# A change to a kernel

A Trainium2 kernel in raw Bass. Each change is traced through the code before it is run; then its result is given, and at the end why.

## The inputs

From the reference program:

~~~python
kernel_name = 'mk_xattn_ffn_d1_seqx_r8_d5d75f'
~~~

The reference program's inputs, by name, type and shape:

~~~text
x: float32 [8, 56, 128]
ctx_1024: float32 [8, 1500, 128]
L0_xattn_Wq: float32 [128, 1024]
L0_xattn_Wk: float32 [128, 1024]
L0_xattn_Wv: float32 [128, 1024]
L0_xattn_Wo: float32 [1024, 128]
L0_ffn_phi_w: float32 [2048, 128]
L0_ffn_phi_b: float32 [2048]
L0_ffn_expert_w: float32 [64, 128, 128]
L0_ffn_expert_b: float32 [64, 128]
~~~

## The kernel

This version passes the check below. Parts that the changes do not touch are left out, as marked.

~~~python
from contextlib import ExitStack
import concourse.bass as bass
from concourse import mybir
F32 = mybir.dt.float32
F32R = mybir.dt.float32r
ALU = mybir.AluOpType
ACT = mybir.ActivationFunctionType
AX = mybir.AxisListType
def xattn_softmoe_kernel(
    nc: bass.Bass,
    x: bass.AP,
    ctx_1024: bass.AP,
# ... lines 13 to 21 left out
):
    B, T, D = x.shape
    M = ctx_1024.shape[1]
    INNER = Wq.shape[1]
    DH = 64
    HEADS = INNER // DH
    ROWS = HEADS * T
    NT = ROWS // 128
    NC = 12
    CK = M // NC
    KB = 3
# ... lines 33 to 35 left out
    PT = 2 * T
# ... lines 37 to 39 left out
    N_EXP, _, H = expert_w.shape
    SLOTS = phi_w.shape[0]
    P_SLOT = SLOTS // N_EXP
    NS = SLOTS // 128
    EPT = 128 // P_SLOT
    NQ = TOK // PT
    LC = SLOTS // 512
    BW = 256
    BR = SLOTS // BW
    assert ROWS == NT * 128 and NT == 7 and M == NC * CK and KW <= 512 and D == 128
    GROUPS = ((0, 2), (2, 5), (5, 7))
    NG = len(GROUPS)
    NP = 5
    PLACES = ((0, 1, 2, 3, 4, 0, 1), (3, 4, 0, 1, 2, 3, 4))
    def wait(eng, sem, value):
        if isinstance(value, int) and value <= 0:
            return
        eng.wait_ge(sem, value)
    with ExitStack() as ctx:
        def sem(name):
            return ctx.enter_context(nc.semaphore(name))
        def sb(name, shape, dt=F32):
            return ctx.enter_context(nc.sbuf_tensor(name, shape, dt))
# ... lines 63 to 65 left out
        misc = ctx.enter_context(nc.psum_tensor("misc", [128, 2, 512], F32))
        ident = sb("ident", [128, 128])
        zero = sb("zero", [128, 1])
        neghalf = sb("neghalf", [128, NQ])
        x_sb = sb("x_sb", [PT, NQ, D])
        b_hl = sb("b_hl", [128, BW], F32R)
        pick = sb("pick", [128, BR], F32R)
# ... lines 73 to 79 stand in the diff
        lnrs = sb("lnrs", [PT, NQ])
        place = [(nc.sbuf_base + 63) // 64 * 64]
        def at(name, shape, dt, address):
            return nc.alloc_sbuf_tensor_at(name, shape, dt, offset=address)
        def nbytes(shape):
            n = 4
            for d in shape[1:]:
                n *= d
            return n
        def take(name, shape, dt=F32):
            address = place[0]
            place[0] += (nbytes(shape) + 31) // 32 * 32
            return at(name, shape, dt, address), address
# ... lines 93 to 95 left out
        prob0, prob_at = take("prob0", [128, M])
        prob = [prob0, take("prob1", [128, M])[0]]
        ctx_nh0, n0_at = take("ctx_nh0", [CK, NC, D], F32R)
        ctx_nl0, _ = take("ctx_nl0", [CK, NC, D], F32R)
        ctx_nh1, n1_at = take("ctx_nh1", [CK, NC, D], F32R)
        ctx_nl1, _ = take("ctx_nl1", [CK, NC, D], F32R)
        ctx_th1, t1_at = take("ctx_th1", [D, M], F32R)
        ctx_tl1, _ = take("ctx_tl1", [D, M], F32R)
        qk_h1, _ = take("qk_h1", [D, HEADS, T], F32R)
        qk_l1, _ = take("qk_l1", [D, HEADS, T], F32R)
# ... lines 106 to 117 stand in the diff
        rbc, rbc_at = take("rbc", [128, 384])
        small, _ = take("small", [128, 36])
        bankmax = small[:, 0:2 * KB].rearrange("p (u k) -> p u k", u=2)
        negmax, den, rden = small[:, 6:8], small[:, 8:22], small[:, 22:36]
        half_stat, _ = take("half_stat", [PT, P_SLOT])
# ... lines 123 to 129 stand in the diff
        KB4 = 4096
        wq_sb = at("wq_sb", [D, INNER], F32, pT_h_at)
        wk_sb = at("wk_sb", [D, INNER], F32, pT_h_at + KB4)
        wqT = at("wqT", [128, HEADS // 2, D], F32, pT_h_at + 2 * KB4)
        wkT = at("wkT", [128, HEADS // 2, D], F32, pT_h_at + 3 * KB4)
        xn = at("xn", [PT, NQ, D], F32, pT_h_at + 4 * KB4)
# ... lines 136 to 159 stand in the diff
        xt_var = at("xt_var", [128, NS], F32, rbc_at + 512)
        xt_rs = at("xt_rs", [128, NS], F32, rbc_at + 576)
        xt_nb = at("xt_nb", [128, NS], F32, rbc_at + 640)
# ... lines 163 to 174 left out
        setup_act = sem("setup_act")
        setup_dve = sem("setup_dve")
        ctx0_in = [sem(f"ctx0_in{k}") for k in range(KB)]
# ... lines 178 to 181 left out
        ctxT_hi = sem("ctxT_hi")
        ctxT_lo = sem("ctxT_lo")
# ... lines 184 to 189 stand in the diff
        bmax_dve = sem("bmax_dve")
        negmax_dve = sem("negmax_dve")
        exp_act = sem("exp_act")
        turned_pe = sem("turned_pe")
        pT_hi = sem("pT_hi")
        pT_lo = sem("pT_lo")
        pv_pe = sem("pv_pe")
# ... lines 197 to 205 left out
        phi_in = sem("phi_in")
# ... lines 207 to 213 left out
        phi_cp = sem("phi_cp")
# ... lines 215 to 218 left out
        x2nT_act = sem("x2nT_act")
        logit_pe = sem("logit_pe")
        logit_act = sem("logit_act")
        dmax_dve = sem("dmax_dve")
        cmax_dve = sem("cmax_dve")
        dsub_pool = sem("dsub_pool")
# ... lines 225 to 263 left out
        S0, S1, S2, T0, T1, ACC, M0, M1 = range(8)
# ... lines 265 to 272 left out
        def rounds_of_qk(t):
            return min(4, -(-(-(-128 * (t + 1) // T)) // 4))
# ... lines 275 to 281 left out
        def _(sp):
            sp.dma_start(x_sb[:, :, :], x_v).then_inc(x_in, 16)
            for k in range(KB):
                chunks = slice(CPB * k, CPB * k + CPB)
                sp.dma_start(ctx_raw[:, chunks, :], ctx_v[0][:, chunks, :]).then_inc(ctx0_in[k], 16)
            sp.dma_start(wv_sb[:, :], Wv).then_inc(wvo_in, 16)
            sp.dma_start(wo_sb[:, :, :], Wo.rearrange("(j p) n -> p j n", p=128)).then_inc(wvo_in, 16)
            def load_ctx(b):
                sp.wait_ge(ctxT_pe, KB * b)
                sp.wait_ge(ctx_nat, b)
                sp.dma_start(ctx_raw[:, :, :], ctx_v[b]).then_inc(ctx_in, 16)
            def spread_rden(n, a, grp):
# ... lines 294 to 296 left out
                sp.wait_ge(rden_dve, n)
                sp.dma_start(row.rearrange("(r t) -> r t", t=w), rden[:, a * NT + t0:a * NT + t1]).then_inc(rden_out, 16)
                sp.wait_ge(rden_out, 16 * n)
                wait(sp, oT_dve, n - 1)
                sp.dma_start(rbc[:, 0:128 * w], row.partition_broadcast(128)).then_inc(rbc_in, 16)
            load_ctx(1)
# ... lines 303 to 309 stand in the diff
                spread_rden(NG * b + 1, b % 2, 0)
# ... lines 311 to 317 stand in the diff
                             eb_v[n].partition_broadcast(P_SLOT)).then_inc(eb_in, 16)
            sp.wait_ge(pv_pe, NG * B)
            sp.dma_start(ew[:, :, :], expert_w.rearrange("n d h -> d n h")).then_inc(ew_in, 16)
            for part, (q0, q1) in enumerate(PARTS):
                sp.wait_ge(out_dve, part + 1)
                sp.dma_start(out_v[:, q0:q1, :], out_sb[:, q0:q1, :]).then_inc(stored, 16)
            sp.wait_ge(stored, 16 * len(PARTS))
        @block.gpsimd
        def _(pool):
            gp = nc.gpsimd
            gp.memset(ident[:, :], 0.0).then_inc(zeroed, 1)
            gp.memset(zero[:, :], 0.0).then_inc(zeroed, 1)
            gp.memset(neghalf[:, :], -0.5).then_inc(zeroed, 1)
# ... lines 331 to 335 left out
            gp.tensor_tensor(pick[:, :], ident[:, 0:BR], ident[:, 32:32 + BR], ALU.add).then_inc(pick_ready, 1)
            def split_ctx(b, a, first=False):
# ... lines 338 to 342 left out
                wait(pool, pv_pe, NG * (b - 1))
                gp.tensor_tensor(ctx_nh[a][:, :, :].rearrange("p j d -> p (j d)"),
                                 ctx_raw[:, :, :].rearrange("p j d -> p (j d)"),
                                 zero[0:CK, :].broadcast_to([CK, NC * D]), ALU.add).then_inc(nat_hi, 1)
# ... lines 347 to 361 stand in the diff
                                 ALU.pow).then_inc(ln_rs, 1)
            def by_expert(ap):
                return ap[:, :].rearrange("p (n s) -> p n s", n=N_EXP)
            def dispatch_shift(q):
                pool.wait_ge(dmax_dve, 2 * (q + 1))
                gp.tensor_tensor(by_expert(disp[q]), by_expert(logit[q]),
                                 dmax[q][:, :].unsqueeze(2).broadcast_to([PT, N_EXP, P_SLOT]),
                                 ALU.subtract).then_inc(dsub_pool, 1)
            def dispatch_scale(q):
                pool.wait_ge(drec_dve, q + 1)
                gp.tensor_tensor(by_expert(disp[q]), by_expert(disp[q]),
                                 dsum[q][:, :].unsqueeze(2).broadcast_to([PT, N_EXP, P_SLOT]),
                                 ALU.mult).then_inc(disp_pool, 1)
            def combine_scale(q, end=SLOTS):
# ... lines 376 to 380 left out
            def combine_shift(q, n0=0, n1=N_EXP):
                pool.wait_ge(cmax_dve, q + 1)
                if q == LAST:
                    pool.wait_ge(last_dsub, LC)
                gp.tensor_tensor(by_expert(comb[q])[:, n0:n1, :], by_expert(logit[q])[:, n0:n1, :],
                                 cmax[q][:, :].unsqueeze(1).broadcast_to([PT, n1 - n0, P_SLOT]),
                                 ALU.subtract).then_inc(csub_pool, 1)
# ... lines 388 to 393 left out
            def slot_root(r):
# ... lines 395 to 397 left out
                gp.tensor_scalar(xt_var[:, ks], xt_mv[:, ks, 1], EPS, None, ALU.add).then_inc(var_pool, 1)
                pool.wait_ge(var_pool, r + 1)
                gp.tensor_tensor(xt_rs[:, ks], xt_var[:, ks], neghalf[:, 0:4], ALU.pow).then_inc(rs_pool, 1)
                pool.wait_ge(rs_pool, r + 1)
                gp.tensor_tensor(xt_nb[:, ks], xt_nb[:, ks], xt_rs[:, ks], ALU.mult).then_inc(nb_pool, 1)
# ... lines 403 to 409 stand in the diff
                             ALU.add).then_inc(bias_hi, 1)
            pool.wait_ge(bias_hi, 1)
            gp.tensor_tensor(b_hl[32:64, :], b_raw[32:64, :], b_hl[32:64, :].bitcast(F32),
# ... lines 413 to 430 stand in the diff
            combine_shift(1)
            root(3, 2, 3)
# ... lines 433 to 452 left out
        def _(pe):
            mm = nc.tensor.matmul
            tr = nc.tensor.transpose
            def turn_ctx(b, k, m, first=False):
                if first:
                    pe.wait_ge(ctx0_in[k], 16)
                else:
                    pe.wait_ge(ctx_in, 16 * b)
# ... lines 461 to 471 stand in the diff
                    last = tr(bank(k)[:, 128 * c:128 * c + 128], w[:, 128 * j:128 * j + 128], ident[:, :])
                last.then_inc(setup_pe, 1)
# ... lines 474 to 503 left out
            pe.wait_ge(setup_act, 3)
            head_pairs(wqT, wkT, 0, T1, S0)
            pe.wait_ge(ctxT_lo, 1)
            turn_ctx(0, 2, 1, first=True)
# ... lines 508 to 514 stand in the diff
                hi = qk_h[a][:, :, :].rearrange("p h t -> p (h t)")[:, rows]
                lo = qk_l[a][:, :, :].rearrange("p h t -> p (h t)")[:, rows]
                for k in range(KB):
# ... lines 518 to 521 left out
                    mm(o, lo, ctx_th[a][:, keys], start=False, stop=True).then_inc(scores_pe, 1)
            def turn_probs(g, u, k):
                m = (KB * u + k) % 2
                wait(pe, pT_lo, KB * g + k - 1)
# ... lines 526 to 531 left out
                last.then_inc(turned_pe, 1)
            def context_product(b, grp, chunks, by_bank=False):
# ... lines 534 to 538 left out
                if chunks[0] == 0:
                    if not by_bank:
                        pe.wait_ge(pT_lo, KB * (b * NT + t1))
                    pe.wait_ge(ctx_nat, b + 1)
                    wait(pe, oT_dve, NG * b + grp)
                for j in chunks:
                    if by_bank and j % CPB == 0:
                        pe.wait_ge(pT_lo, KB * (b * NT + t1 - 1) + j // CPB + 1)
# ... lines 547 to 550 left out
                if chunks[-1] == NC - 1:
                    last.then_inc(pv_pe, 1)
# ... lines 553 to 563 left out
            def turn_phi(n, k):
                for c in range(4):
                    last = tr(bank(k)[:, 128 * c:128 * c + 128], phi_sb[:, 4 * n + c, :], ident[:, :])
                last.then_inc(phi_pe, 1)
            def turn_y(q, k):
                pe.wait_ge(y_act, q + 1)
                tr(bank(k)[0:PT, 0:D], yT[:, PT * q:PT * q + PT], ident[:, :]).then_inc(yturn_pe, 1)
# ... lines 571 to 573 left out
            def logits(q, c):
                o = bank(LOGIT_BANKS[q][c])[0:PT, :]
                mm(o, x2nT[:, PT * q:PT * q + PT], phiT[:, 512 * c:512 * c + 512], start=True, stop=False)
                for e in range(512 // BW):
                    row = 512 // BW * c + e
                    last = mm(o[:, BW * e:BW * e + BW], pick[:, row:row + 1].broadcast_to([128, PT]),
                              b_hl[:, :], start=False, stop=(e == 512 // BW - 1))
# ... lines 581 to 589 stand in the diff
                if b in (2, 4, 6) and t == 6:
                    turn_y((b - 2) // 2, M1)
                if b in (3, 5, 7) and t == 1:
                    turn_x2n((b - 3) // 2, M1)
                if b == B - 1 and t == 2:
                    pe.wait_ge(x2nT_act, 3)
                    logits(2, 0)
                if b == B - 1 and t == 3:
                    pe.wait_ge(logit_act, 2 * LC + 1)
# ... lines 599 to 624 stand in the diff
                    pe.wait_ge(phi_cp, LC)
                    pe.wait_ge(bias_lo, 1)
                    pe.wait_ge(pick_ready, 1)
                    logits(i - 1, 0)
                if b in (3, 5) and t == 5:
# ... lines 630 to 636 stand in the diff
                if b == B - 1 and t == 3:
                    pe.wait_ge(logit_act, 2 * LC + 2)
                    logits(2, 3)
# ... lines 640 to 646 stand in the diff
                if a == 0 and b > 0 and t == 5:
                    project(1).then_inc(y_pe, 1)
# ... lines 649 to 658 left out
            def half(b, first=False):
                i, a = b // 2, b % 2
                for t in range(NT):
                    g = b * NT + t
                    before = g > 0
# ... lines 664 to 673 stand in the diff
                        turn_probs(g - 1, u, 1)
# ... lines 675 to 681 stand in the diff
                            turn_weight(wv_sb, 0, ACC)
# ... lines 683 to 694 stand in the diff
                            pe.wait_ge(qk_lo, 3)
                            head_products(wvT, wo_sb, 2, M0)
                            pe.wait_ge(qk_lo, 4)
                            turn_ctx(1, 0, 1)
                        if t == 3:
                            pe.wait_ge(setup_act, 7)
                            head_products(wvT, wo_sb, 1, ACC)
                            pe.wait_ge(setup_dve, 6)
                            turn_ctx(1, 1, 0)
                            pe.wait_ge(ctxT_lo, KB + 1)
                            head_products(wvT, wo_sb, 3, M1)
                        if t == 4:
                            pe.wait_ge(setup_dve, 7)
                            turn_ctx(1, 2, 1)
                            pe.wait_ge(setup_act, 8)
# ... lines 710 to 728 left out
            def turn_comb(q):
                pe.wait_ge(comb_pool, q + 1)
                for r in range(4):
# ... lines 732 to 735 left out
                    elif q == 2:
                        pe.wait_ge(logit_act, 3 * LC + r + 1)
# ... lines 738 to 747 left out
            pe.wait_ge(logit_act, 2 * LC + 3)
            pe.wait_ge(rden_dve, NG * B)
# ... lines 750 to 754 left out
            pe.wait_ge(logit_act, 3 * LC)
            pe.wait_ge(oT_dve, NG * B)
# ... lines 757 to 765 left out
            pe.wait_ge(x2nT_act, NQ)
# ... lines 767 to 824 left out
        def _(act):
            act.dma_start(wq_sb[:, :], Wq).then_inc(wq_in, 16)
            act.dma_start(wk_sb[:, :], Wk).then_inc(wk_in, 16)
            def copy_out(n, dst, k, scale=None):
                act.wait_ge(setup_pe, n)
                if scale:
                    return nc.scalar.mul(dst, blocks4(bank(k)), scale).then_inc(setup_act, 1)
                return nc.scalar.copy(dst, blocks4(bank(k))).then_inc(setup_act, 1)
# ... lines 833 to 845 stand in the diff
                               turned[0:CK, (KB * u + k) % 2, :].rearrange("p (c r) -> p c r", c=CPB)
                               ).then_inc(pT_hi, 1)
            def exp_tile(g, u, a, t):
                act.wait_ge(negmax_dve, g + 1)
                nc.scalar.activation(prob[u][:, :].rearrange("p (k w) -> p k w", k=KB), scores[:, :, 0:KW],
                                     ACT.Exp, bias=negmax[:, u:u + 1],
                                     accum_out=den[:, a * NT + t:a * NT + t + 1]).then_inc(exp_act, 1)
            def copy_y(q):
                act.wait_ge(y_pe, q + 1)
                nc.scalar.copy(yT[:, PT * q:PT * q + PT], misc[:, 1, 0:PT]).then_inc(y_act, 1)
            def copy_last_rbc():
                act.wait_ge(rbc_pe, 1)
                act.wait_ge(oT_dve, NG * B - 1)
                nc.scalar.copy(rbc[:, 0:256], misc[:, 0, 0:256]).then_inc(rbc_act, 1)
            def copy_phi(n, k):
                act.wait_ge(phi_pe, n + 1)
                nc.scalar.copy(phiT[:, 512 * n:512 * n + 512], bank(k)).then_inc(phi_cp, 1)
            def copy_x2nT(q, k):
                act.wait_ge(x2nT_pe, q + 1)
                nc.scalar.copy(x2nT[:, PT * q:PT * q + PT], bank(k)[:, 0:PT]).then_inc(x2nT_act, 1)
            def copy_logits(q, c):
                act.wait_ge(logit_pe, LC * q + c + 1)
# ... lines 868 to 876 left out
            def dispatch_exp(q):
                act.wait_ge(dsub_pool, q + 1)
                nc.scalar.activation(disp[q][:, :], disp[q][:, :], ACT.Exp).then_inc(dexp_act, 1)
            def last_dispatch_exp(c):
                cols = slice(512 * c, 512 * c + 512)
                act.wait_ge(last_dsub, c + 1)
                nc.scalar.activation(disp[LAST][:, cols], disp[LAST][:, cols], ACT.Exp).then_inc(last_dexp, 1)
            def combine_exp(q):
                act.wait_ge(csub_pool, NQ + 1 if q == LAST else q + 1)
# ... lines 886 to 893 stand in the diff
                    combine_exp((b - 5) // 2)
                if b in (3, 5, 7) and t == 1:
                    copy_x2nT((b - 3) // 2, M1)
                if b == B - 1 and t == 2:
                    copy_logits(2, 0)
                if b == B - 1 and t == 3:
# ... lines 900 to 911 stand in the diff
                    copy_logits(2, 1)
                if b == B - 1 and t == 3:
# ... lines 914 to 920 left out
            def half(b, first=False):
                i, a = b // 2, b % 2
                for t in range(NT):
# ... lines 924 to 930 left out
                    if before:
                        hi_probs(g - 1, 1 - u, (t - 1) % NT, 1)
                        hi_probs(g - 1, 1 - u, (t - 1) % NT, 2)
# ... lines 934 to 942 stand in the diff
                        if t == 3:
                            copy_out(14, wvo[:, 1:8:2, :], ACC)
# ... lines 945 to 951 left out
            copy_out(3, wkT[:, 0:4, :], S2)
            hi_ctx(0, 0, 0, 1)
# ... lines 954 to 961 stand in the diff
            G = B * NT
            hi_probs(G - 1, 1, NT - 1, 0)
            hi_probs(G - 1, 1, NT - 1, 1)
            copy_last_rbc()
            hi_probs(G - 1, 1, NT - 1, 2)
# ... lines 967 to 985 left out
            def copy_xtT(r):
                act.wait_ge(xtT_pe, r + 1)
                nc.scalar.copy(xtT[:, 4 * r:4 * r + 4, :], blocks4(bank(RING[r]))).then_inc(xtT_act, 1)
# ... lines 989 to 999 left out
        def _(dve):
# ... lines 1001 to 1020 left out
            def copy_out(n, dst, k, scale=None):
                dve.wait_ge(setup_pe, n)
                if scale:
                    return v.tensor_scalar(dst, blocks4(bank(k)), scale, None, ALU.mult).then_inc(setup_dve, 1)
                return v.tensor_copy(dst, blocks4(bank(k))).then_inc(setup_dve, 1)
            def lo_ctx(b, a, k, m):
                dve.wait_ge(ctxT_hi, KB * b + (k + 1))
# ... lines 1028 to 1035 stand in the diff
                                ALU.subtract).then_inc(qk_lo, 1)
            def row_max(g, u):
                for k in range(KB):
                    dve.wait_ge(scores_pe, KB * g + (k + 1))
# ... lines 1040 to 1044 left out
            def lo_probs(g, u, t, k):
                dve.wait_ge(pT_hi, KB * g + (k + 1))
                dst = slice(CPB * k, CPB * k + CPB)
                place = PLACES[g // NT % 2][t]
                v.tensor_tensor(pT_l[0:CK, place, dst, :],
                                turned[0:CK, (KB * u + k) % 2, :].rearrange("p (c r) -> p c r", c=CPB),
                                pT_h[0:CK, place, dst, :].bitcast(F32), ALU.subtract).then_inc(pT_lo, 1)
            def invert(b, grp):
                t0, t1 = GROUPS[grp]
                tiles = slice(b % 2 * NT + t0, b % 2 * NT + t1)
                dve.wait_ge(exp_act, b * NT + t1)
                v.reciprocal(rden[:, tiles], den[:, tiles]).then_inc(rden_dve, 1)
            def normalise(b, grp):
# ... lines 1058 to 1066 left out
                dve.wait_ge(pv_pe, n)
                if a == 0 and grp == 0:
                    wait(dve, y_pe, b // 2)
# ... lines 1070 to 1072 left out
            def residual(q):
                dve.wait_ge(yturn_pe, q + 1)
                v.tensor_tensor(x_sb[:, q, :], x_sb[:, q, :], misc[0:PT, 1, 0:D], ALU.add).then_inc(x1_dve, 1)
# ... lines 1076 to 1081 left out
            def dispatch_max(q, part):
                dve.wait_ge(logit_act, LC * q + 2 * part + 2)
# ... lines 1084 to 1086 left out
            def combine_max_part(q, part):
                dve.wait_ge(logit_act, LC * (q + 1))
# ... lines 1089 to 1094 left out
            def combine_max(q):
                dve.wait_ge(logit_act, LC * (q + 1))
                v.tensor_reduce(cmax[q][:, :], by_slot(logit[q][:, :]), AX.X, ALU.max).then_inc(cmax_dve, 1)
            def dispatch_sum(q, part):
                dve.wait_ge(dexp_act, q + 1)
                half_n = slice(N_EXP // 2 * part, N_EXP // 2 * part + N_EXP // 2)
                v.tensor_reduce(dsum[q][:, half_n], by_expert(disp[q][:, :])[:, half_n, :], AX.X,
                                ALU.add).then_inc(dsum_dve, 1)
# ... lines 1103 to 1115 left out
            def combine_sum(q):
                dve.wait_ge(cexp_act, q + 1)
                v.tensor_reduce(csum[q][:, :], by_slot(comb[q][:, :]), AX.X, ALU.add).then_inc(csum_dve, 1)
# ... lines 1119 to 1124 left out
            def last_shift(c):
                lg, dp, mx, _ = last_part(c)
                dve.wait_ge(logit_pe, LC * LAST + c + 1)
                v.tensor_reduce(mx, lg, AX.X, ALU.max).then_inc(last_dmax, 1)
                dve.wait_ge(last_dmax, c + 1)
                v.tensor_tensor(dp, lg, mx.unsqueeze(2).broadcast_to([PT, EPB, P_SLOT]),
                                ALU.subtract).then_inc(last_dsub, 1)
            def last_sum(c):
                _, dp, _, sm = last_part(c)
                dve.wait_ge(last_dexp, c + 1)
                v.tensor_reduce(sm, dp, AX.X, ALU.add).then_inc(last_dsum, 1)
# ... lines 1136 to 1162 left out
            def half(b, first=False):
                i, a = b // 2, b % 2
                for t in range(NT):
# ... lines 1166 to 1179 left out
                        invert(b, 0)
                    if t == 5:
# ... lines 1182 to 1201 stand in the diff
                        if t == 3:
                            lo_ctx(1, 1, 1, 0)
                            copy_out(15, wvo[:, 9:16:2, :], M1)
# ... lines 1205 to 1208 left out
            dve.wait_ge(setup_pe, 5)
            v.tensor_copy(xnT[:, :], bank(ACC)[:, 0:TOK]).then_inc(setup_dve, 1)
# ... lines 1211 to 1217 stand in the diff
            invert(B - 1, 2)
            normalise(B - 1, 1)
            lo_probs(G - 1, 1, NT - 1, 0)
            lo_probs(G - 1, 1, NT - 1, 1)
            lo_probs(G - 1, 1, NT - 1, 2)
# ... lines 1223 to 1241 left out
            def add_expert_bias(r):
                dve.wait_ge(yt_pe, r + 1)
                v.tensor_tensor(yt[:, 4 * r:4 * r + 4, :], blocks4(bank(SLOT_BANKS[r])),
                                eb[:, 4 * r:4 * r + 4, :], ALU.add).then_inc(yt_dve, 1)
# ... lines 1246 to 1271 left out
            for part, (q0, q1) in enumerate(PARTS):
                dve.wait_ge(y2_pe, part + 1)
                v.tensor_tensor(out_sb[:, q0:q1, :], x_sb[:, q0:q1, :],
                                bank(SLOT_BANKS[part])[0:PT, 0:D * (q1 - q0)].rearrange("p (q d) -> p q d", d=D),
                                ALU.add).then_inc(out_dve, 1)
# ... lines 1277 to 1297 left out
~~~

## The check

Each version is built for the chip and then run in the instruction-level simulator with its race detector on. The run must end, and the outputs must be finite and agree with the reference within bounds. A version can fail by a data race, a semaphore race, a deadlock, NaN or inf, wrong values, a read of memory that it has not written, or a refusal by the build. The simulator fills memory that was never written with NaN and refuses most reads of bytes that still belong to an earlier tile.

## Change 1, to the kernel above

~~~diff
--- before.py
+++ after.py
@@ -73,7 +73,6 @@
         x2n = sb("x2n", [PT, NQ, D])
         xnT = sb("xnT", [D, TOK])
         x2nT = yT = xnT
-        phiT = sb("phiT", [D, SLOTS])
         lnbuf = sb("lnbuf", [PT, NQ, 6])
         lnmv = sb("lnmv", [PT, NQ, 2])
         lnvar = sb("lnvar", [PT, NQ])
@@ -106,12 +105,13 @@
         ctx_th0, t0_at = take("ctx_th0", [D, M], F32R)
         ctx_tl0, _ = take("ctx_tl0", [D, M], F32R)
         qk_h0, _ = take("qk_h0", [D, HEADS, T], F32R)
+        wqk, wqk_at = take("wqk", [D, HEADS, D])
         qk_l0, _ = take("qk_l0", [D, HEADS, T], F32R)
+        qk_raw, qk_raw_at = take("qk_raw", [D, HEADS, T])
+        logit1, logit1_at = take("logit1", [PT, SLOTS])
         ctx_raw, raw_at = take("ctx_raw", [CK, NC, D])
-        qk_raw, _ = take("qk_raw", [D, HEADS, T])
         ctx_nh, ctx_nl, ctx_th, ctx_tl = [ctx_nh0, ctx_nh1], [ctx_nl0, ctx_nl1], [ctx_th0, ctx_th1], [ctx_tl0, ctx_tl1]
         qk_h, qk_l = [qk_h0, qk_h1], [qk_l0, qk_l1]
-        wqk, wqk_at = take("wqk", [D, HEADS, D])
         wvo, _ = take("wvo", [D, HEADS, D])
         oT, oT_at = take("oT", [D, 2, HEADS, T])
         oT_cols = oT[:, :, :, :].rearrange("p b h t -> p b (h t)")
@@ -123,7 +123,7 @@
         rden_row = nc.dram_tensor("rden_row", [NG, 128, 3], F32, kind="Internal").ap()
         logit0, phi_at = take("logit0", [PT, SLOTS])
         disp0, disp0_at = take("disp0", [PT, SLOTS])
-        logit1, _ = take("logit1", [PT, SLOTS])
+        phiT, phiT_at = take("phiT", [D, SLOTS])
         _, stat0_at = take("stat0", [PT, 96])
         _, stat1_at = take("stat1", [PT, 96])
         assert place[0] <= nc.sbuf_usable_end
@@ -136,24 +136,33 @@
         wv_sb = at("wv_sb", [D, INNER], F32, pT_h_at + 3 * TILE)
         wo_sb = at("wo_sb", [128, HEADS // 2, D], F32, pT_h_at + 3 * TILE + KB4)
         wvT = at("wvT", [128, HEADS // 2, D], F32, pT_h_at + 3 * TILE + 2 * KB4)
+        AHEAD = (6, 7, 2, 3, 4, 5)
+        QKB = nbytes([1, HEADS, T])
+        NA = T * len(AHEAD)
+        ahead = at("ahead", [D, len(AHEAD), HEADS, T], F32, qk_raw_at - 3 * QKB)
+        assert qk_raw_at - 3 * QKB >= wqk_at
+        wqk_h = at("wqk_h", [D, HEADS, D], F32R, phi_at)
+        wqk_l = at("wqk_l", [D, HEADS, D], F32R, disp0_at)
+        xa_h = at("xa_h", [D, NA], F32R, phiT_at)
+        xa_l = at("xa_l", [D, NA], F32R, phiT_at + 4 * NA)
         KB8 = 8192
         phi_sb = at("phi_sb", [128, NS, D], F32, phi_at)
-        b_raw = at("b_raw", [128, BW], F32, disp0_at)
+        b_raw = at("b_raw", [128, BW], F32, logit1_at + 2 * QKB)
         logit = [logit0, logit1, at("logit2", [PT, SLOTS], F32, t0_at), at("logit3", [PT, SLOTS], F32, t1_at + KB8)]
-        disp = [disp0, at("disp1", [PT, SLOTS], F32, wqk_at), at("disp2", [PT, SLOTS], F32, t0_at + KB8),
+        disp = [disp0, at("disp1", [PT, SLOTS], F32, wqk_at), at("disp2", [PT, SLOTS], F32, n0_at),
                 at("disp3", [PT, SLOTS], F32, t1_at)]
         comb = logit
-        stats_at = [stat0_at, stat1_at, t0_at + 2 * KB8, t0_at + 2 * KB8 + 384]
+        stats_at = [stat0_at, stat1_at, t0_at + KB8, t0_at + KB8 + 384]
         dmax = [at(f"dmax{q}", [PT, N_EXP], F32, stats_at[q]) for q in range(NQ)]
         dsum = dmax
         cmax = [at(f"cmax{q}", [PT, P_SLOT], F32, stats_at[q] + 256) for q in range(NQ)]
         csum = cmax
         combT = at("combT", [128, NS, TOK], F32, pT_h_at)
         ew = at("ew", [D, N_EXP, H], F32, pT_l_at)
-        eb = at("eb", [128, NS, H], F32, n0_at)
+        eb = at("eb", [128, NS, H], F32, prob_at)
         xt = at("xt", [128, NS, D], F32, disp0_at)
         xtT = at("xtT", [128, NS, 128], F32, wqk_at)
-        yt = at("yt", [128, NS, H], F32, raw_at)
+        yt = at("yt", [128, NS, H], F32, t0_at)
         out_sb = at("out_sb", [PT, NQ, D], F32, oT_at + 2048)
         xt_st = at("xt_st", [128, NS, 6], F32, rbc_at)
         xt_mv = at("xt_mv", [128, NS, 2], F32, rbc_at + 384)
@@ -184,6 +193,12 @@
         qk_pe = sem("qk_pe")
         qk_hi = sem("qk_hi")
         qk_lo = sem("qk_lo")
+        wqk_hi = sem("wqk_hi")
+        wqk_lo = sem("wqk_lo")
+        xa_hi = sem("xa_hi")
+        xa_lo = sem("xa_lo")
+        ahead_pe = sem("ahead_pe")
+        ahead_act = sem("ahead_act")
         qkb_hi = sem("qkb_hi")
         qkb_lo = sem("qkb_lo")
         scores_pe = sem("scores_pe")
@@ -303,7 +318,6 @@
             sp.wait_ge(bias_zero, 1)
             for p in (0, 32):
                 sp.dma_start(b_raw[p:p + BR, :], phi_b.rearrange("(c e) -> c e", c=BR)).then_inc(bias_in, 16)
-            sp.dma_start(phi_sb[:, :, :], phi_w.rearrange("(k p) d -> p k d", p=128)).then_inc(phi_in, 16)
             for b in range(B):
                 if b > 0:
                     spread_rden(NG * b, (b + 1) % 2, 2)
@@ -311,7 +325,10 @@
                 if b + 2 < B:
                     load_ctx(b + 2)
                 spread_rden(NG * b + 2, b % 2, 1)
-            sp.wait_ge(pv_pe, NG * (B - 1))
+                if b == 1:
+                    sp.wait_ge(ahead_pe, HEADS)
+                    sp.dma_start(phi_sb[:, :, :], phi_w.rearrange("(k p) d -> p k d", p=128)).then_inc(phi_in, 16)
+            sp.wait_ge(turned_pe, KB * B * NT)
             eb_v = expert_b.rearrange("(k n) h -> n k h", n=EPT)
             for n in range(EPT):
                 sp.dma_start(eb[n * P_SLOT:(n + 1) * P_SLOT, :, :],
@@ -347,15 +364,35 @@
                 pool.wait_ge(nat_hi, b + 1)
                 gp.tensor_tensor(ctx_nl[a][:, :, :], ctx_raw[:, :, :],
                                  ctx_nh[a][:, :, :].bitcast(F32), ALU.subtract).then_inc(ctx_nat, 1)
-            def split_qk(i):
-                pool.wait_ge(qk_lo, 4 * (i + 1))
-                wait(pool, scores_pe, KB * 2 * NT * i)
-                gp.tensor_tensor(qk_h[1][:, :, :].rearrange("p h t -> p (h t)"),
-                                 qk_raw[:, :, :].rearrange("p h t -> p (h t)"),
-                                 zero[:, :].broadcast_to([D, ROWS]), ALU.add).then_inc(qkb_hi, 1)
-                pool.wait_ge(qkb_hi, i + 1)
-                gp.tensor_tensor(qk_l[1][:, :, :], qk_raw[:, :, :],
-                                 qk_h[1][:, :, :].bitcast(F32), ALU.subtract).then_inc(qkb_lo, 1)
+            def split_qk(b):
+                a = b % 2
+                if b == 1:
+                    pool.wait_ge(qk_lo, 4)
+                    raw = qk_raw[:, :, :]
+                else:
+                    pool.wait_ge(ahead_act, HEADS)
+                    pool.wait_ge(scores_pe, KB * NT * (b - 1))
+                    raw = ahead[:, AHEAD.index(b), :, :]
+                gp.tensor_tensor(qk_h[a][:, :, :], raw, zero[:, :].unsqueeze(2).broadcast_to([D, HEADS, T]),
+                                 ALU.add).then_inc(qkb_hi, 1)
+                pool.wait_ge(qkb_hi, b)
+                gp.tensor_tensor(qk_l[a][:, :, :], raw, qk_h[a][:, :, :].bitcast(F32),
+                                 ALU.subtract).then_inc(qkb_lo, 1)
+            def split_weights():
+                pool.wait_ge(setup_act, 5)
+                pool.wait_ge(setup_dve, 4)
+                gp.tensor_tensor(wqk_h[:, :, :], wqk[:, :, :], zero[:, :].unsqueeze(2).broadcast_to([D, HEADS, D]),
+                                 ALU.add).then_inc(wqk_hi, 1)
+                gp.tensor_tensor(xa_h[:, 0:PT], xnT[:, 3 * PT:4 * PT], zero[:, :].broadcast_to([D, PT]), ALU.add)
+                gp.tensor_tensor(xa_h[:, PT:NA], xnT[:, PT:3 * PT], zero[:, :].broadcast_to([D, 2 * PT]),
+                                 ALU.add).then_inc(xa_hi, 1)
+                pool.wait_ge(wqk_hi, 1)
+                gp.tensor_tensor(wqk_l[:, :, :], wqk[:, :, :], wqk_h[:, :, :].bitcast(F32),
+                                 ALU.subtract).then_inc(wqk_lo, 1)
+                pool.wait_ge(xa_hi, 1)
+                gp.tensor_tensor(xa_l[:, 0:PT], xnT[:, 3 * PT:4 * PT], xa_h[:, 0:PT].bitcast(F32), ALU.subtract)
+                gp.tensor_tensor(xa_l[:, PT:NA], xnT[:, PT:3 * PT], xa_h[:, PT:NA].bitcast(F32),
+                                 ALU.subtract).then_inc(xa_lo, 1)
             def root(n, q0, q1):
                 pool.wait_ge(ln_var, n + 1)
                 gp.tensor_tensor(lnrs[:, q0:q1], lnvar[:, q0:q1], neghalf[0:PT, q0:q1],
@@ -403,7 +440,8 @@
             gp.memset(b_raw[:, :], 0.0).then_inc(bias_zero, 1)
             root(0, 0, NQ)
             split_ctx(0, 0, first=True)
-            split_qk(0)
+            split_qk(1)
+            split_weights()
             split_ctx(1, 1)
             pool.wait_ge(bias_in, 32)
             gp.tensor_tensor(b_hl[:, :], b_raw[:, :], zero[:, :].broadcast_to([128, BW]),
@@ -413,18 +451,21 @@
                              ALU.subtract).then_inc(bias_lo, 1)
             pool.wait_ge(bias_lo, 1)
             split_ctx(2, 0)
-            split_qk(1)
+            split_qk(2)
+            split_qk(3)
             split_ctx(3, 1)
             root(1, 0, 1)
+            split_qk(4)
             split_ctx(4, 0)
-            split_qk(2)
+            split_qk(5)
             dispatch_shift(0)
             split_ctx(5, 1)
             combine_shift(0)
             root(2, 1, 2)
+            split_qk(6)
             split_ctx(6, 0)
             dispatch_scale(0)
-            split_qk(3)
+            split_qk(7)
             combine_scale(0)
             dispatch_shift(1)
             split_ctx(7, 1)
@@ -461,11 +502,16 @@
                 for c in range(CPB):
                     last = tr(misc[:, m, CK * c:CK * c + CK], ctx_raw[:, CPB * k + c, :], ident[0:CK, 0:CK])
                 last.then_inc(ctxT_pe, 1)
-            def make_qk(i, r, m):
+            def make_qk(r, m):
                 for c in range(4):
                     last = mm(misc[:, m, PT * c:PT * c + PT], wqk[:, 4 * r + c, :],
-                              xnT[:, bass.ds(i * PT, PT)], start=True, stop=True)
+                              xnT[:, 0:PT], start=True, stop=True)
                 last.then_inc(qk_pe, 1)
+            def ahead_head(h, m):
+                o = misc[:, m, 0:NA]
+                mm(o, wqk_h[:, h, :], xa_h[:, :], start=True, stop=False)
+                mm(o, wqk_h[:, h, :], xa_l[:, :], start=False, stop=False)
+                mm(o, wqk_l[:, h, :], xa_h[:, :], start=False, stop=True).then_inc(ahead_pe, 1)
             def turn_weight(w, half, k):
                 for c in range(4):
                     j = 4 * half + c
@@ -508,7 +554,7 @@
             pe.wait_ge(setup_act, 4)
             pe.wait_ge(setup_dve, 3)
             pe.wait_ge(ctxT_lo, 2)
-            make_qk(0, 0, 0)
+            make_qk(0, 0)
             def make_scores(g, a, t):
                 wait(pe, exp_act, g)
                 rows = slice(128 * t, 128 * t + 128)
@@ -581,9 +627,17 @@
                 last.then_inc(logit_pe, 1)
             def mid_step(b, t):
                 q = (b - 4) // 2
-                if b == 2 and t == 0:
-                    pe.wait_ge(phi_in, 16)
-                    turn_phi(0, M0)
+                if b == 1 and t == 0:
+                    pe.wait_ge(wqk_lo, 1)
+                    pe.wait_ge(xa_lo, 1)
+                    ahead_head(0, 0)
+                    ahead_head(1, 1)
+                if b == 1 and 1 <= t <= 5:
+                    pe.wait_ge(ahead_act, 2 * t + 2)
+                    ahead_head(2 * t + 2, 1)
+                if b == 1 and t == 5:
+                    pe.wait_ge(ctxT_lo, KB * (b + 2))
+                    ahead_head(13, 0)
                 if b in (4, 6) and t == 0:
                     pe.wait_ge(logit_act, LC * q + 2)
                     logits(q, 3)
@@ -599,26 +653,43 @@
                     logits(2, 2)
             def end_step(b, t):
                 i, a, q = b // 2, b % 2, (b - 4) // 2
+                if b == 1 and t == 0:
+                    pe.wait_ge(ahead_act, 1)
+                    ahead_head(2, 0)
+                    pe.wait_ge(ahead_act, 2)
+                    ahead_head(3, 1)
                 if 1 <= t <= 3 and b < B - 1:
                     if t > 1:
                         pe.wait_ge(ctxT_lo, KB * (b + 1) + t - 1)
+                    elif b == 1:
+                        pe.wait_ge(ahead_act, 3)
                     elif b == 2:
-                        pe.wait_ge(phi_cp, 1)
+                        pe.wait_ge(ahead_act, HEADS)
+                    elif b == 3:
+                        pe.wait_ge(phi_cp, LC)
                     elif b in (4, 6):
                         pe.wait_ge(logit_act, LC * (q + 1))
                     turn_ctx(b + 1, t - 1, 0)
-                if a == 1 and 2 <= t <= 5 and b < B - 1:
-                    if t > 2:
-                        pe.wait_ge(qk_lo, 4 * (i + 1) + t - 2)
-                    else:
-                        wait(pe, x2nT_act, i)
-                    make_qk(i + 1, t - 2, 1)
-                if b == 2 and t <= 2:
-                    if t == 0:
-                        pe.wait_ge(qk_lo, 4 * (i + 1))
-                    else:
-                        pe.wait_ge(phi_cp, t + 1)
-                    turn_phi(t + 1, M1)
+                if b == 1 and 1 <= t <= 4:
+                    pe.wait_ge(ahead_act, 2 * t + 3)
+                    ahead_head(2 * t + 3, 1)
+                if b == 1 and t == 5:
+                    pe.wait_ge(ahead_act, 13)
+                    ahead_head(14, 1)
+                    pe.wait_ge(ahead_act, 14)
+                    ahead_head(15, 0)
+                if b == 2 and t == 2:
+                    pe.wait_ge(phi_in, 16)
+                    turn_phi(0, M1)
+                if b == 2 and t == 3:
+                    pe.wait_ge(phi_cp, 1)
+                    turn_phi(1, M1)
+                if b == 2 and t == 5:
+                    pe.wait_ge(ctxT_lo, KB * (b + 2))
+                    turn_phi(2, M0)
+                if b == 2 and t == 6:
+                    pe.wait_ge(phi_cp, 3)
+                    turn_phi(3, M0)
                 if b in (3, 5) and t == 4:
                     pe.wait_ge(ctxT_lo, KB * (b + 2))
                     pe.wait_ge(x2nT_act, i)
@@ -630,7 +701,6 @@
                     pe.wait_ge(logit_act, LC * (i - 1) + 1)
                     logits(i - 1, 1)
                 if b in (3, 5) and t == 6:
-                    pe.wait_ge(qk_lo, 4 * (i + 1) + 4)
                     logits(i - 1, 2)
                 if b == B - 1 and t == 2:
                     logits(2, 1)
@@ -640,7 +710,7 @@
                 if a == 0 and b > 0 and t == 4:
                     pe.wait_ge(oT_dve, NG * b)
                     if b == 2:
-                        pe.wait_ge(phi_cp, LC)
+                        pe.wait_ge(phi_cp, 2)
                     else:
                         pe.wait_ge(logit_act, LC * q + 3)
                     project(0)
@@ -664,10 +734,10 @@
                     u = (g + 1) % 2
                     if t == 0:
                         pe.wait_ge(ctxT_lo, KB * (b + 1))
-                        if a == 1:
-                            pe.wait_ge(qkb_lo, i + 1)
-                    if a == 0:
-                        pe.wait_ge(qk_lo, i * 4 + rounds_of_qk(t))
+                        if b > 0:
+                            pe.wait_ge(qkb_lo, b)
+                    if b == 0:
+                        pe.wait_ge(qk_lo, rounds_of_qk(t))
                     make_scores(g, a, t)
                     if before:
                         turn_probs(g - 1, u, 0)
@@ -675,7 +745,7 @@
                     mid_step(b, t)
                     if first:
                         if t == 0:
-                            make_qk(0, 1, 1)
+                            make_qk(1, 1)
                             pe.wait_ge(setup_dve, 1)
                             head_pairs(wqT, wkT, 2, T0, T1)
                             pe.wait_ge(wvo_in, 32)
@@ -683,12 +753,12 @@
                             pe.wait_ge(setup_act, 5)
                             pe.wait_ge(setup_dve, 4)
                             pe.wait_ge(qk_lo, 1)
-                            make_qk(0, 2, 0)
+                            make_qk(2, 0)
                         if t == 1:
                             pe.wait_ge(setup_act, 6)
                             turn_weight(wv_sb, 1, ACC)
                             pe.wait_ge(qk_lo, 2)
-                            make_qk(0, 3, 1)
+                            make_qk(3, 1)
                         if t == 2:
                             pe.wait_ge(setup_dve, 5)
                             head_products(wvT, wo_sb, 0, ACC)
@@ -833,13 +903,15 @@
             def hi_ctx(b, a, k, m):
                 act.wait_ge(ctxT_pe, KB * b + (k + 1))
                 nc.scalar.copy(ctx_th[a][:, KW * k:KW * k + KW], misc[:, m, 0:KW]).then_inc(ctxT_hi, 1)
-            def hi_qk(i, r, m):
-                act.wait_ge(qk_pe, i * 4 + (r + 1))
-                if r == 0:
-                    wait(act, qkb_lo, i)
+            def hi_qk(r, m):
+                act.wait_ge(qk_pe, r + 1)
                 both = misc[:, m, 0:4 * PT].rearrange("p (h b t) -> p b h t", h=4, b=2)
                 nc.scalar.copy(qk_raw[:, 4 * r:4 * r + 4, :], both[:, 1])
                 nc.scalar.copy(qk_h[0][:, 4 * r:4 * r + 4, :], both[:, 0]).then_inc(qk_hi, 1)
+            def copy_head(h, m):
+                act.wait_ge(ahead_pe, h + 1)
+                nc.scalar.copy(ahead[:, :, h, :],
+                               misc[:, m, 0:NA].rearrange("p (b t) -> p b t", t=T)).then_inc(ahead_act, 1)
             def hi_probs(g, u, t, k):
                 act.wait_ge(turned_pe, KB * g + (k + 1))
                 nc.scalar.copy(pT_h[0:CK, PLACES[g // NT % 2][t], CPB * k:CPB * k + CPB, :],
@@ -886,8 +958,13 @@
                 nc.scalar.activation(comb[q][:, :], comb[q][:, :], ACT.Exp).then_inc(cexp_act, 1)
             def mid_step(b, t):
                 q = (b - 4) // 2
-                if b == 2 and t == 0:
-                    copy_phi(0, M0)
+                if b == 1 and t == 0:
+                    copy_head(0, 0)
+                    copy_head(1, 1)
+                if b == 1 and 1 <= t <= 5:
+                    copy_head(2 * t + 2, 1)
+                if b == 1 and t == 5:
+                    copy_head(13, 0)
                 if b in (4, 6) and t == 0:
                     copy_logits(q, 3)
                 if b in (5, 7) and t == 0:
@@ -900,12 +977,20 @@
                     copy_logits(2, 2)
             def end_step(b, t):
                 i, a, q = b // 2, b % 2, (b - 4) // 2
+                if b == 1 and t == 0:
+                    copy_head(2, 0)
+                    copy_head(3, 1)
                 if 1 <= t <= 3 and b < B - 1:
                     hi_ctx(b + 1, 1 - a, t - 1, 0)
-                if a == 1 and 2 <= t <= 5 and b < B - 1:
-                    hi_qk(i + 1, t - 2, 1)
-                if b == 2 and t <= 2:
-                    copy_phi(t + 1, M1)
+                if b == 1 and 1 <= t <= 4:
+                    copy_head(2 * t + 3, 1)
+                if b == 1 and t == 5:
+                    copy_head(14, 1)
+                    copy_head(15, 0)
+                if b == 2 and 2 <= t <= 3:
+                    copy_phi(t - 2, M1)
+                if b == 2 and t >= 5:
+                    copy_phi(t - 3, M0)
                 if b in (3, 5) and t >= 4:
                     copy_logits(i - 1, t - 4)
                 if b == B - 1 and t == 2:
@@ -934,9 +1019,9 @@
                     if first:
                         if t == 0:
                             copy_out(10, wvT[:, 0:4, :], ACC)
-                            hi_qk(0, 2, 0)
+                            hi_qk(2, 0)
                         if t == 1:
-                            hi_qk(0, 3, 1)
+                            hi_qk(3, 1)
                         if t == 2:
                             copy_out(12, wvo[:, 0:8:2, :], ACC)
                             hi_ctx(1, 1, 0, 1)
@@ -954,8 +1039,8 @@
             hi_ctx(0, 0, 1, 0)
             copy_out(6, wqk[:, 0:8:2, :], T1, SCALE)
             hi_ctx(0, 0, 2, 1)
-            hi_qk(0, 0, 0)
-            hi_qk(0, 1, 1)
+            hi_qk(0, 0)
+            hi_qk(1, 1)
             copy_out(8, wqk[:, 8:16:2, :], T0, SCALE)
             for b in range(B):
                 half(b, first=(b == 0))
@@ -1028,8 +1113,8 @@
                 cols = slice(KW * k, KW * k + KW)
                 v.tensor_tensor(ctx_tl[a][:, cols], misc[:, m, 0:KW], ctx_th[a][:, cols].bitcast(F32),
                                 ALU.subtract).then_inc(ctxT_lo, 1)
-            def lo_qk(i, r, m):
-                dve.wait_ge(qk_hi, i * 4 + (r + 1))
+            def lo_qk(r, m):
+                dve.wait_ge(qk_hi, r + 1)
                 both = misc[:, m, 0:4 * PT].rearrange("p (h b t) -> p b h t", h=4, b=2)
                 hs = slice(4 * r, 4 * r + 4)
                 v.tensor_tensor(qk_l[0][:, hs, :], both[:, 0], qk_h[0][:, hs, :].bitcast(F32),
@@ -1182,20 +1267,18 @@
                         invert(b, 1)
                     if 2 <= t <= 4 and b < B - 1 and not first:
                         lo_ctx(b + 1, 1 - a, t - 2, 0)
-                    if a == 1 and 3 <= t <= 6 and b < B - 1:
-                        lo_qk(i + 1, t - 3, 1)
                     ffn_step(b, t)
                     if g > 0:
                         lo_probs(g - 1, 1 - u, (t - 1) % NT, 1)
                         lo_probs(g - 1, 1 - u, (t - 1) % NT, 2)
                     if first:
                         if t == 0:
-                            lo_qk(0, 1, 1)
+                            lo_qk(1, 1)
                             copy_out(9, wqk[:, 9:16:2, :], T1, SCALE)
-                            lo_qk(0, 2, 0)
+                            lo_qk(2, 0)
                         if t == 1:
                             copy_out(11, wvT[:, 4:8, :], ACC)
-                            lo_qk(0, 3, 1)
+                            lo_qk(3, 1)
                         if t == 2:
                             copy_out(13, wvo[:, 8:16:2, :], M0)
                             lo_ctx(1, 1, 0, 1)
@@ -1211,7 +1294,7 @@
             lo_ctx(0, 0, 1, 0)
             copy_out(7, wqk[:, 1:8:2, :], S0, SCALE)
             lo_ctx(0, 0, 2, 1)
-            lo_qk(0, 0, 0)
+            lo_qk(0, 0)
             for b in range(B):
                 half(b, first=(b == 0))
             G = B * NT
~~~

### Trace

1. The hunks, in order.
 - phiT, logit1, qk_raw and wqk move in SBUF.
 - `ahead`, `wqk_h`, `wqk_l`, `xa_h` and `xa_l` are laid over other buffers.
 - b_raw, disp2, stats 2 and 3, eb and yt move.
 - Six semaphores are added.
 - SP loads phi at b=1 after `ahead_pe`, and eb after all of `turned_pe`.
 - Pool gains `split_weights` and a per-batch `split_qk`.
 - PE gains `ahead_head` in misc banks M0 and M1; `make_qk` serves batches 0 and 1 only. The turn_phi steps move.
 - ACT gains `copy_head`; DVE loses its later `lo_qk`.

2. Sizes. NT=7 gives ROWS=896; INNER=1024 fits the 4 KiB weight tiles, so HEADS=16, T=56, PT=112, B=8. QKB=4*16*56=3584 and NA=336. The order is qk_h0, wqk (8192), qk_l0 (3584), qk_raw (3584), logit1 (8192). `ahead` starts at qk_raw_at-10752, which is wqk_at+1024. Slots 0 and 1 (batches 6, 7) end exactly at qk_l0. Slot 2 (batch 2) is qk_l0, slot 3 (batch 3) is qk_raw, and slots 4 and 5 (batches 4, 5) are logit1[0:7168]. b_raw is at logit1_at+7168 for 1024 bytes, so it is clear of slot 5. phiT only changes place, so the total barely moves.

3. Does `copy_head` destroy live data? PE at b=1, t=0 waits ctxT_lo 6 and `qkb_lo` 1, issues scores, then waits `wqk_lo` 1 and `xa_lo` 1 before `ahead_head(0, 0)`. By then split_qk(1) has read qk_raw and split_weights has read wqk and xnT. Batch 0's scores precede on PE, and the Trainium skill says matmuls complete in program order, so qk_l0 is dead. ACT waits `ahead_pe`. Closed.

4. Are the split sources complete? `setup_act` 5 and `setup_dve` 4 are the waits PE already makes before make_qk round 2, which needs wqk[8..11], hence copies 8 and 9. xnT is an earlier DVE copy. Columns 336:448 then 112:336 match AHEAD=(6,7,2,3,4,5). The first xa_h op has no increment, but the next Pool op carries `xa_hi`. The Trainium skill says each Q7 core works through its own share before the next instruction, and that completion needs all eight cores. Both ops use the same partitions, so the second one's completion covers the first. F32R operands and N=336 fit one bank.

5. Banks in b=1. t=0: heads 0 (M0) and 1 (M1); the end step waits 1 then 2 for heads 2 and 3. t=1: wait 4, head 4 on M1; wait 3, turn_ctx(2,0) on M0; wait 5, head 5 on M1. t=3: wait 8, head 8; ctxT_lo 8, turn_ctx(2,2); wait 9, head 9. t=5: wait 12, head 12 on M1; ctxT_lo 9, head 13 on M0; wait 13, head 14 on M1; wait 14, head 15 on M0. Each wait names the copy that emptied that bank, and ACT copies in the same order. Sixteen increments match HEADS.

6. Could this circle? PE's end at t=0 waits on ACT's mid-step copies of heads already issued. The wait for ctxT_lo 9 needs DVE's lo_ctx of t=4. Neither needs a later PE instruction in the printed lines.

7. `split_qk(b)` for b=2..7 waits `scores_pe` 21*(b-1), the last score of batch b-2 that used the same half. For b=2 the raw slot equals qk_l0: qk_h is formed first, `qkb_hi` 2 is waited, then the subtraction runs in place over identical addresses. For b=3 the wait is 42, the end of batch 1; for b=7 it is 126. PE waits `qkb_lo` b at t=0. Pool's split_qk(3) sits before split_ctx(3), which is needed only in batch 3, so nothing waits backwards. split_qk(7) needs batch 5's scores and precedes dispatch_shift(1), whose disp1 covers slots 0 and 1.

8. logit1 against slots 4 and 5: copy_logits(1, ...) begins at b=5, t=4, and PE waited `qkb_lo` 5 at b=5, t=0. The bias reads of b_raw end long before. Closed.

9. phi. SP waits `ahead_pe` 16, after which wqk_h, wqk_l, xa_h and xa_l have no reader. phi_sb then covers wqk_h, and copy_phi covers xa. In b=2, turn_ctx at t=1 waits `ahead_act` 16, freeing both banks. phi 0 and 1 go to M1 at t=2 and 3. project waits phi_cp 2. phi 2 waits ctxT_lo 12 on M0 and phi 3 waits phi_cp 3. b=3 turn_ctx waits phi_cp 4. Four copies match LC.

10. The removed `qk_lo` wait before logits(i-1, 2) guarded M1 from make_qk, which no longer runs there. The previous M1 reader is copy_x2nT, covered by `x2nT_act` at t=4. The wait that went with hi_qk's r==0 is replaced by the `ahead_pe` chain of step 3.

11. Tail buffers. disp2 on n0 is written after dmax_dve 6, which needs logits(2,3), issued at the end of b=7, t=3. Batch 6's last context product uses n0; its place in PE's order is left out, though group 0 of batch 7 is due around then. eb on prob waits turned_pe 168, so every prob reader is done. 8*M reaches 8192 bytes, since ctx_1024 gives M=1500. Stats at t0+8192 lie in ctx_t0 or qk_h0, dead after batch 6's scores.

12. Weighing: no printed access is left unordered, and counts and bank handovers agree. The riskiest new access is copy_head writing into wqk, qk_l0 and qk_raw; it is closed by `pe.wait_ge(wqk_lo, 1)` with `pe.wait_ge(qkb_lo, b)` ahead of it. What remains is the unprinted order in the tail. The forecast is a pass.

Verdict before the run: it passes the check (chance of passing: 77 in 100).

### Result

The version failed with a data race.

~~~text
RaceCondition: Single-core race (core 0)
WRITE(disp1_96) without proper synchronization with prior op READ(ahead_87) which is Pool instruction #53, but this WRITE is only synchronized with Pool instructions through #52.
Prior Instruction I-387 :  PL TensorTensor wait:S[qkb_hi]>=7 out=[dt.float32r@qk_l1_60_set:[[896, 128], [1, 896]]] in=[dt.float32@ahead_87_set+896:[[5376, 128], [1, 896]], dt.float32@qk_h1_59_set:[[896, 128], [1, 896]]] op=AluOpType.subtract  update:S[qkb_lo]++1
Current Instruction I-391 :  PL TensorTensor wait:S[dmax_dve]>=4 out=[dt.float32@disp1_96_set:[[2048, 112], [1, 2048]]] in=[dt.float32@logit1_67_set:[[2048, 112], [1, 2048]], dt.float32@dmax1_100_set:[[64, 112], [1, 64], [0, 32]]] op=AluOpType.subtract  update:S[dsub_pool]++1
~~~

## Trying a fix

The race is inside Pool. Prior I-387, instruction #53, is the subtraction of `split_qk(7)`: it waits `qkb_hi` 7, reads `ahead` at element 896 (slot 1, batch 7) and increments `qkb_lo`. Current I-391 is `dispatch_shift(1)`, writing `disp1` after only `dmax_dve` 4. `disp1` covers wqk_at to wqk_at+8192; slot 1 covers wqk_at+4608 to wqk_at+8192. `qkb_hi` 7 proves #52 only. `dmax_dve` 4 follows PE's `qkb_lo` 6 wait, so it covers slot 0 but not batch 7's read. Laying `ahead` over wqk set this off. A repair can order the `disp1` write after the seventh `qkb_lo` increment. A wait before `dispatch_shift(1)` does so and leaves `split_qk(7)` early. Slots 4 and 5 under logit1 are already covered by PE's `qkb_lo` waits.

~~~diff
--- before.py
+++ after.py
@@ -468,4 +468,5 @@
             split_qk(7)
             combine_scale(0)
+            pool.wait_ge(qkb_lo, B - 1)
             dispatch_shift(1)
             split_ctx(7, 1)
~~~

Seven calls of `split_qk` give `qkb_lo` exactly seven increments, all issued before the new wait, so B - 1 = 7 counts the subtraction that reads slot 1. The wait needs no later instruction of any engine and cannot circle. No space or count changes. The remaining risk is a second fault in the tail, where disp2, eb, yt and the moved stats rest partly on left-out lines; their printed orderings look sound, so a pass is likelier. Chance of passing: 85 in 100.

The patched version failed with a data race.

~~~text
RaceCondition: Single-core race (core 0)
WRITE(ew_108) without proper synchronization with prior op WRITE(eb_109) that updates eb_in to 16, but this WRITE only waited on eb_in >= 0. Both are SDMA packets (numbered per (queue, engine) ring, over the whole run, in the order their producers registered them): prior is packets on HWDGE queue of SP (qSPDynamicHW) engines 0,1,2,3,4,5,6,7,8,9,10,11,12,13,14,15 (#62 on engine 0); current is packets on HWDGE queue of SP (qSPDynamicHW) engines 0,1,2,3,4,5,6,7,8,9,10,11,12,13,14,15 (#66 on engine 0): the two DMAs spray these bytes over their engines differently (or the simulator does not know wh [cut]
[cut]
~~~

### A second try, on top of the first

The first fault is gone, and one it hid now shows. The DMA writing `ew` meets bytes that the earlier `eb` DMAs wrote, with no counted wait on `eb_in`; the message is cut after that. 128-column banks hold four blocks, so H is 128; `ew` takes 64 experts times 512 bytes, 32768. Five places of TILE=6144 make 30720, so `ew` at `pT_l_at` likely runs 2048 bytes into prob0. Moving `eb` to `prob_at` set this off. A wait would leave `ew` overwriting `eb`, so the two need separate bytes. `eb` at n0_at-4096 needs 4096 bytes from ctx_nh0, where `disp2` now starts; `disp2` moves up by 4096 and ends exactly at ctx_nl0's end, 12288. `turned_pe` 168 also follows batch 6's products on PE.

~~~diff
--- before.py
+++ after.py
@@ -150,5 +150,5 @@
         b_raw = at("b_raw", [128, BW], F32, logit1_at + 2 * QKB)
         logit = [logit0, logit1, at("logit2", [PT, SLOTS], F32, t0_at), at("logit3", [PT, SLOTS], F32, t1_at + KB8)]
-        disp = [disp0, at("disp1", [PT, SLOTS], F32, wqk_at), at("disp2", [PT, SLOTS], F32, n0_at),
+        disp = [disp0, at("disp1", [PT, SLOTS], F32, wqk_at), at("disp2", [PT, SLOTS], F32, n0_at + KB4),
                 at("disp3", [PT, SLOTS], F32, t1_at)]
         comb = logit
@@ -160,5 +160,5 @@
         combT = at("combT", [128, NS, TOK], F32, pT_h_at)
         ew = at("ew", [D, N_EXP, H], F32, pT_l_at)
-        eb = at("eb", [128, NS, H], F32, prob_at)
+        eb = at("eb", [128, NS, H], F32, n0_at - KB4)
         xt = at("xt", [128, NS, D], F32, disp0_at)
         xtT = at("xtT", [128, NS, 128], F32, wqk_at)
~~~

`eb` then covers the end of prob1 and the first 4096 bytes of ctx_nh0, and `disp2` starts where it ends. All prob readers and batch 6's context products precede `turned_pe` 168 in PE order. `ew` should end well below `eb`. No count or allocation total changes. The risk is a buffer placed in left-out lines over these bytes, or another tail fault that the race hid. A pass is somewhat likelier than not. Chance of passing: 76 in 100.

The patched version passed the check.

The pass confirms both repairs together under the check; no run tested the `eb` and `disp2` moves apart, and the patched version was not run on a chip. The patch cures the overlap by giving `eb` and `ew` separate bytes. It gives up the layout of `eb` wholly over prob and the start of `disp2` at `n0_at`. The second try's "128-column banks" is wrong: a bank has 512 columns and holds four blocks of 128. Where the pT_l places end rests on left-out lines, as does the freedom of the new bytes. The printed lines show no further place to mend.

## Why change 1 failed

For the first fault, the checker does not take Pool program order as completion: here the `disp1` write over bytes that an earlier Pool instruction reads needs a wait or an explicit drain that proves that read complete, the wait on its own increment or on one ordered after its completion. This is shown by the first message. Before the change `split_qk` read `qk_raw`, which shared no bytes with `disp1`.

For the second, two DMA writes to the same bytes are not ordered by standing on one queue, and a wait between them would still let the later one destroy data that `add_expert_bias` has yet to read. Two buffers that are both needed at the same time must lie apart. Before the change `eb` lay at `n0_at`, beyond both prob tiles.

On a chip the first pair looks harmless. Both operands start at partition 0, and the Trainium skill's GPSIMD page has each core finish its share of an instruction before starting the next, on the same 16 partitions. So the checker alone objects there and the wait satisfies it; no chip run shows this. The second pair is a real overlap of live data.

The trace in hindsight. Step 7 went wrong. It saw the overlap and closed it with "precedes dispatch_shift(1), whose disp1 covers slots 0 and 1". Precedence on the Pool queue was taken as completion for the checker. The printed code answers this: `split_qk` itself puts `pool.wait_ge(qkb_hi, b)` between two Pool operations, and `slot_root` waits between its Pool steps, while `dispatch_shift` waits on `dmax_dve` alone.

Step 11 missed the second fault. It tested `eb` against the readers of prob and against M, but not against `ew`, the large buffer laid from `pT_l_at`, whose 32768 bytes exceed five places of 6144. The patched version keeps the two apart.

Step 12's "no printed access is left unordered" falls with both. Its two closing lines, `pe.wait_ge(wqk_lo, 1)` and `pe.wait_ge(qkb_lo, b)`, do order the writes of `copy_head` as it says, but they do not cover batch 7's read against the Pool write to `disp1`.

To carry over. When a buffer moves so that a Pool write lands on bytes an earlier Pool instruction reads, follow the write's waits back to that read's completion, by its own increment or by one ordered after it, since this checker does not accept Pool order alone, and judge the chip separately by the cores' partition shares. When a buffer moves under the tail of the kernel, also compare its bytes with the full length of every overlay live at the same time, not only with the old readers of its new place.
